# A change to a kernel

A Trainium2 kernel in raw Bass. Each change is traced through the code before it is run; then its result is given, and at the end why.

## The inputs

From the reference program:

~~~python
kernel_name = 'mk_decoder_postln_d1_seqx_r8_d7e14a'
~~~

The reference program's inputs, by name, type and shape:

~~~text
x: float32 [2, 512, 128]
ctx_1024: float32 [2, 154, 128]
L0_attn_wq: float32 [128, 128]
L0_attn_wk: float32 [128, 128]
L0_attn_wv: float32 [128, 128]
L0_attn_in_proj_w: float32 [384, 128]
L0_attn_in_proj_b: float32 [384]
L0_attn_out_w: float32 [128, 128]
L0_attn_out_b: float32 [128]
L0_xattn_Wq: float32 [128, 128]
L0_xattn_bq: float32 [128]
L0_xattn_Wk: float32 [128, 128]
L0_xattn_bk: float32 [128]
L0_xattn_Wv: float32 [128, 128]
L0_xattn_bv: float32 [128]
L0_xattn_Wo: float32 [128, 128]
L0_xattn_bo: float32 [128]
L0_ffn_wg: float32 [8, 128]
L0_ffn_w1: float32 [8, 256, 128]
L0_ffn_w3: float32 [8, 256, 128]
L0_ffn_w2: float32 [8, 128, 256]
~~~

## The kernel

This version passes the check below. Parts that the changes do not touch are left out, as marked.

~~~python
import numpy as np
import concourse.bass as bass
from concourse import mybir
from contextlib import ExitStack
FP32 = mybir.dt.float32
BF16 = mybir.dt.bfloat16
FP32R = mybir.dt.float32r
U32 = mybir.dt.uint32
ALU = mybir.AluOpType
ACT = mybir.ActivationFunctionType
AX = mybir.AxisListType
B, S, D = 2, 512, 128
SC = 154
H, HD = 16, 8
G = 4
NG = H // G
QT = S // 128
E, I = 8, 256
FT = E * I // 128
WC = 4
PARTS = 3
ROWS = PARTS * PARTS * HD
KR = 96
SCP = 160
TAIL = SC - 128
NEG = -1e30
SCALE = float(np.float32(HD) ** np.float32(-0.5))
EPS = 1e-5
NU = 2 * B * NG
W_A = {n: i for i, n in enumerate(["wq", "wk", "wv", "iq", "iqs", "ik", "iks", "iv", "ivs", "out"])}
W_X = {n: i for i, n in enumerate(["q", "qs", "k", "ks", "v", "o"])}
C_CA, C_SA, C_CQ, C_SQ = 0, S, 2 * S, 3 * S
C_CK, C_SK = 4 * S, 4 * S + SC
C_ID = 4 * S + 2 * SC
C_IOTA = C_ID + 128
C_POW = C_IOTA + E
NC32 = C_POW + QT
H_ID, H_MA, H_MB, H_SEL = 0, 128, 256, 384
NC16 = H_SEL + E * 128
def unit(u):
    return u // (B * NG), u // NG % B, u % NG
def a_banks(u):
    if unit(u)[0] == 0:
        out = []
        for i in range(QT):
            n = min(G, QT // (i + 1)) if i < 2 else 1
            for j in range(0, G, n):
                out.append(([(i, j + k) for k in range(n)], 128 * (i + 1)))
        return out
    blocks = [(i, j) for i in range(QT) for j in range(G)]
    return [(blocks[k:k + 3], SC) for k in range(0, QT * G, 3)]
def b_banks(u):
    if unit(u)[0] == 0:
        out = [[(0, j, 0)] for j in range(G)]
        out += [[(1, j, 0), (3, j, S - 128)] for j in range(G)]
        out += [[(2, j, 0), (2, j + 1, 256)] for j in range(0, G, 2)]
        return out
    return [[(0, j, 0)] for j in range(G)] + [[(1, None, 0)]]
def masks(u, kt):
    return 2 * QT * u + {0: 2, 1: 4, 3: 6, 2: 8}[kt]
def a_base(u):
    return sum(len(a_banks(v)) for v in range(u))
def b_base(u):
    return sum(len(b_banks(v)) for v in range(u))
P = dict(second=3.0, pace=4.0, ctx=40.0, gap=8.0, stack=6.0, mt=1.5, b=8.0, bc=6.0, pv=1.0,
         w1=65.0, w3=115.0, w2=60.0, wlead=9.0, wstep=6.0, ln=3.0, cq=1.5,
         cq2=2.0, rows=1.5, ont=1.5, op=1.5, xt=2.0, wt=8.0, last=0.45)
def make_plan():
    items = []
    n = [0]
    def at(t, kind, *args):
        items.append((t, n[0], kind, args))
        n[0] += 1
    for b in range(B):
        t = -20.0 if b == 0 else P["second"]
        d = 1.0 if b == 0 else P["pace"]
        at(t, "U", b, "q")
        at(t + d, "U", b, "k")
        at(t + 2 * d, "H", b, "q")
        at(t + 3 * d, "H", b, "k")
        at(t + 3 * d + 0.1, "SPLIT", b, "q"); at(t + 3 * d + 0.2, "SPLIT", b, "k")
        for g in range(NG):
            at(t + 3 * d + 0.3 + P["rows"] * g, "STACK", 0, b, g)
        at(t + 4 * d, "U", b, "v")
        at(t + 5 * d, "VH", b)
    at(-13.7, "TAIL")
    at(P["ctx"], "CK")
    at(P["ctx"] + 0.1, "STACKCK")
    at(P["ctx"] + 1, "CV")
    start, bt_end, stacked = 0.0, 0.0, {}
    for u in range(NU):
        st, b, g = unit(u)
        na = len(a_banks(u))
        nb = len(b_banks(u))
        if st == 1 and g == 0:
            start = max(start + (P["gap"] if b == 0 else 0), stacked[b] + P["stack"])
        width = max(na, nb)
        for k in range(na):
            at(start + k, "A", u, k)
        at(start + na + P["mt"], "MT", u)
        bt = max(start + na + (P["b"] if st == 0 else P["bc"]), bt_end)
        bt_end = bt + width
        step = width / nb
        for k in range(nb):
# ... lines 105 to 117 left out
        at(bt + width + P["pv"] + 1.5, "POC", u)
        at(bt + width + P["pv"] + 3, "OT", u)
        if g == NG - 1:
            c = P["last"] if u == NU - 1 else 1.0
            t = bt + width + P["pv"] + 3 + c * P["ont"]
            at(t, "ONT", st, b)
            t += c * P["op"]
            at(t, "OP", st, b)
            at(t + 0.1, "LN", st, b)
            t += c * P["ln"]
            at(t, "LNX", st, b)
            t += c * P["xt"]
            at(t, "XT", st, b)
            t += c * P["cq"]
            if st == 0:
                at(t, "CQ", b)
                at(t + P["cq2"], "CQ2", b)
# ... lines 135 to 137 left out
                stacked[b] = t + 2 * P["cq2"]
            else:
                at(t, "LG", b)
                at(t + c * 0.7, "GATE", b)
                at(t + c * P["wt"], "WT", b)
        if u == NU - 1:
            end = bt + width + P["pv"] + 2
        start += width
    at(P["w2"], "W2")
    for c in range(2 * WC):
        t = (P["w1"] if c < WC else P["w3"]) + P["wstep"] * (c % WC)
        at(t - P["wlead"], "WD", c)
        at(t, "WS", c)
    for b in range(B):
        for e in range(E):
            at(end + FT * b + 2 * e - 1.6, "BC", b, e)
        for f in range(FT):
            at(end + FT * b + f, "F1", b, f)
            at(end + FT * b + f + 2.6, "F2", b, f)
        t = end + FT * (b + 1) + 2
        at(t, "YE", b)
        at(t + 0.1, "YT", b)
        at(t + 0.2, "LN", 2, b)
        at(t + 0.25, "LNX", 2, b)
        at(t + 0.3, "OUT", b)
    items.sort(key=lambda x: (x[0], x[1]))
    return [(kind, args) for _, _, kind, args in items]
PLAN = make_plan()
JOBS = {"U": 1, "H": 1, "VH": 1, "CK": 2, "CV": 1, "MT": 1, "OT": 1, "ONT": 1, "OP": 1, "XT": 1,
        "CQ": 2, "LG": 1, "WT": 1, "BC": 1, "YT": 1}
def job_numbers():
    numbers, n = {}, 0
    for item in PLAN:
        if item[0] in JOBS:
            numbers[item] = n
            n += JOBS[item[0]]
    return numbers
JOB = job_numbers()
def layer_kernel(nc, xt_d, x_d, ctxt_d, wa_d, wx_d, wg_d, bcol_d, brow_d, c32_d, c16_d, tail_d, w1_d, w3_d, w2_d, out_d):
    scr_q = nc.dram_tensor("scr_q", [2 * B, NG, PARTS, 32, S], BF16, kind="Internal").ap()
    scr_k = nc.dram_tensor("scr_k", [B, NG, PARTS, 32, S], BF16, kind="Internal").ap()
    scr_c = nc.dram_tensor("scr_c", [B, NG, PARTS, 32, SCP], BF16, kind="Internal").ap()
    ctx = ExitStack()
    with ctx:
        def sb(name, shape, dt=FP32):
            return ctx.enter_context(nc.sbuf_tensor(name, shape, dt))
        def sem(name):
            return ctx.enter_context(nc.semaphore(name))
# ... lines 186 to 198 left out
        for b in range(B):
            early = nc.sbuf_tensor(f"kst{b}", [KR, H, S], BF16)
            kst.append(early.__enter__())
            early.__exit__(None, None, None)
            wparts.append([sb(f"w{2 * b + 1}{p}", [128, FT * 128], FP32R) for p in ("high", "low")])
        kstc = sb("kstc", [KR, B, H, SCP], BF16)
        early = nc.sbuf_tensor("ab", [128, 2, 2, S], FP32)
        ab = early.__enter__()
        early.__exit__(None, None, None)
        x_high = sb("x_high", [128, B, S], FP32R)
        x_low = sb("x_low", [128, B, S], FP32R)
# ... lines 210 to 212 left out
        early = nc.sbuf_tensor("v0", [128, QT, H, 32], FP32)
        v_sb = [early.__enter__()]
        early.__exit__(None, None, None)
        w2 = sb("w2", [128, FT * 128])
# ... lines 217 to 224 left out
        early = nc.sbuf_tensor("prob_more", [128, 2, 5 * S], FP32)
        prob_more = early.__enter__()
        early.__exit__(None, None, None)
        silu = sb("silu", [128, 2, S])
        gated = sb("gated", [128, 2, S])
        wbc = sb("wbc", [128, 2, S])
        hid = sb("hid", [128, 4, S])
        stage = sb("stage", [128, 2, FT * 128 // WC])
        po_sb = sb("po_sb", [128, 2, S])
# ... lines 234 to 249 left out
        psA = [ctx.enter_context(nc.psum_tensor(f"psA{i}", [128, 512], FP32)) for i in range(2)]
        psB = [ctx.enter_context(nc.psum_tensor(f"psB{i}", [128, 512], FP32)) for i in range(2)]
        psO = [ctx.enter_context(nc.psum_tensor(f"psO{i}", [128, 512], FP32)) for i in range(2)]
        psJ = [ctx.enter_context(nc.psum_tensor(f"psJ{i}", [128, 512], FP32)) for i in range(2)]
# ... lines 254 to 270 left out
        s_sw = [sem(f"s_sw{i}") for i in range(7)]
        s_st = [[sem(f"s_st{a}_{g}") for g in range(NG)] for a in range(2 * B)]
        s_ck = sem("s_ck")
        s_a = sem("s_a")
        s_ar = sem("s_ar")
        s_mp = sem("s_mp")
        s_mr = [sem("s_mr0"), sem("s_mr1")]
        s_b = sem("s_b")
        s_e = sem("s_e")
        s_mk = sem("s_mk")
        s_pv = sem("s_pv")
        s_po = sem("s_po")
# ... lines 283 to 291 left out
        s_wl = sem("s_wl")
        s_xh = sem("s_xh")
        s_sg = sem("s_sg")
        s_h1 = sem("s_h1")
        s_h3 = sem("s_h3")
        s_si = sem("s_si")
        s_gg = sem("s_gg")
        s_y = sem("s_y")
        s_yT = sem("s_yT")
        s_out = sem("s_out")
        s_dve = sem("s_dve")
        s_pool = sem("s_pool")
        block = ctx.enter_context(nc.Block())
        def job_done(eng, *item):
            n = JOB[(item[0], item[1:])] + JOBS[item[0]] - 1
            eng.wait_ge(j_done[n % 2], n // 2 + 1)
        def wait_stacks(eng, st, b, g):
            eng.wait_ge(s_st[2 * st + b][g], 16 * (PARTS + 1 if st == 0 else PARTS))
            if st == 0:
                eng.wait_ge(s_tail[b], 16 * 2)
            else:
                eng.wait_ge(s_ck, 16 * B * PARTS)
                eng.wait_ge(s_tail[B], 16 * B)
        def prob_at(u, kt, j):
            if unit(u)[0] == 0:
                half = (prob, prob_more)[j // 2]
                base = j % 2 * 1280 + [0, 512, 1024, 896][kt]
                return half[:, u % 2, base:base + S - 128 * kt]
            n = j if kt == 0 else G
            return prob[:, u % 2, n * S:(n + 1) * S]
        @block.sync
        def _(sp):
            def tails(b):
                sp.dma_start(qst[ROWS:KR, b, :, :],
                             bass.AP(tail_d.tensor, 0, [[2 * S, KR - ROWS], [0, H], [1, S]])).then_inc(s_tail[b], 16)
                sp.dma_start(kst[b][ROWS:KR, :, :],
                             bass.AP(tail_d.tensor, S, [[2 * S, KR - ROWS], [0, H], [1, S]])).then_inc(s_tail[b], 16)
# ... lines 329 to 333 left out
            def q_rows(st, b, g):
                for a in range(PARTS):
                    off = (((2 * st + b) * NG + g) * PARTS + a) * 32 * S
                    sp.dma_start(qst[PARTS * HD * a:PARTS * HD * (a + 1), b, G * g:G * g + G, :],
                                 bass.AP(scr_q.tensor, off, [[0, PARTS], [G * S, HD], [1, G * S]])
                                 ).then_inc(s_st[2 * st + b][g], 16)
            def k_rows(b, g):
                off = (b * NG + g) * PARTS * 32 * S
                sp.dma_start(kst[b][0:ROWS, G * g:G * g + G, :],
                             bass.AP(scr_k.tensor, off, [[0, PARTS], [G * S, PARTS * HD], [1, G * S]])
                             ).then_inc(s_st[b][g], 16)
            for kind, args in PLAN:
# ... lines 346 to 380 left out
                elif kind == "STACK":
                    _, b, g = args
                    if g == 0:
                        for a, ready in enumerate((s_cp1, s_cp2, s_cp3)):
                            sp.wait_ge(ready, b + 2)
                            sp.dma_start(scr_q[2 + b][:, a, :, :], part[:, b, a, :]).then_inc(s_sw[5 + b], 16)
                        sp.wait_ge(s_e, b_base(NG * (b + 1)))
                        sp.dma_start(qst[ROWS:ROWS + PARTS, b, :, :],
                                     bass.AP(tail_d.tensor, 0, [[2 * S, PARTS], [0, H], [1, S]])).then_inc(s_sw[5 + b], 16)
                        sp.wait_ge(s_sw[5 + b], 16 * (PARTS + 1))
                    q_rows(1, b, g)
                elif kind == "WD":
# ... lines 393 to 406 left out
        def _(pool):
            steps = [0]
            def link(ins):
                steps[0] += 1
                ins.then_inc(s_pool, 1)
                pool.wait_ge(s_pool, steps[0])
# ... lines 413 to 430 left out
            for kind, args in PLAN:
                if kind == "A":
                    u, k = args
                    if k < len(a_banks(u)) - 1:
                        continue
                    p = u % 2
                    pool.wait_ge(s_ar, a_base(u + 1))
                    if u >= 2:
                        job_done(pool, "MT", u - 2)
                    link(nc.gpsimd.tensor_copy(mpart[:, p, :, 0, :], negm[:, p, :, :]))
# ... lines 441 to 443 left out
                                            ALU.subtract).then_inc(s_mp, 1)
                elif kind == "MK":
                    u, kt = args
                    need = {0: 4, 1: 8, 3: 8, 2: 10}[kt]
                    pool.wait_ge(s_e, b_base(u) + need)
                    base = [0, 512, 1024, 896][kt]
                    for half in (prob, prob_more):
                        diag = half[:, u % 2, :].rearrange("p (j c) -> p j c", j=2)[:, :, base:base + 128]
# ... lines 452 to 459 left out
                elif kind == "F1":
                    b, f = args
                    n = FT * b + f
                    pool.wait_ge(s_si, n + 1)
                    job_done(pool, "BC", b, f // 2)
                    if n >= 2:
                        pool.wait_ge(s_gg, n - 1)
                    nc.gpsimd.tensor_tensor(gated[:, n % 2, :], silu[:, n % 2, :], wbc[:, (E * b + f // 2) % 2, :],
                                            ALU.mult).then_inc(s_sg, 1)
                elif kind == "LN":
                    st, b = args
# ... lines 471 to 475 left out
        def _(pe):
            def bank(n):
                if n >= 2:
                    pe.wait_ge(j_done[n % 2], n // 2)
                return psJ[n % 2]
            for item in PLAN:
                kind, args = item
                if kind == "U":
                    b, w = args
# ... lines 485 to 527 left out
                elif kind == "A":
# ... lines 529 to 531 left out
                        wait_stacks(pe, st, b, g)
                        if u == 0:
                            pe.wait_ge(s_in[1], 16 * 6)
                    n = a_base(u) + k
                    if n >= 2:
                        pe.wait_ge(s_ar, n - 1)
                    ps = psA[n % 2]
                    blocks, width = a_banks(u)[k]
                    for m, (i, j) in enumerate(blocks):
                        h = G * g + j
# ... lines 542 to 558 left out
                elif kind == "B":
                    u, k = args
                    st, b, g = unit(u)
                    if k == 0:
                        pe.wait_ge(s_mr[u % 2], 16 * (u // 2 + 1))
                    n = b_base(u) + k
                    if n >= 2:
                        pe.wait_ge(s_e, n - 1)
                    ps = psB[n % 2]
                    blocks = b_banks(u)[k]
                    if st == 0:
                        for m, (kt, j, c) in enumerate(blocks):
# ... lines 571 to 578 left out
                    else:
                        for j in range(G):
                            h = G * g + j
                            last = nc.tensor.matmul(ps[32 * j:32 * j + 32, :], kstc[:, b, h, 128:SCP], qst[:, b, h, :],
                                                    start=True, stop=True)
                        last.then_inc(s_b, 1)
                elif kind == "PV":
                    u, kt = args
                    st, b, g = unit(u)
                    po = psO[u % 2]
                    if kt == 0:
                        if st == 0 and g == 0:
                            job_done(pe, "VH", b)
                        if st == 1 and b == 0 and g == 0:
                            job_done(pe, "CV")
                        if u >= 2:
                            pe.wait_ge(s_po, u - 1)
                    if st == 0:
                        pe.wait_ge(s_mk, masks(u, kt))
                    else:
                        pe.wait_ge(s_e, b_base(u) + 4 + kt)
                    if st == 0:
                        for j in range(G):
                            last = nc.tensor.matmul(po[32 * j:32 * j + 32, 128 * kt:S], v_sb[b][:, kt, G * g + j, :],
# ... lines 603 to 668 left out
                elif kind == "F1":
                    b, f = args
                    n = FT * b + f
                    cols = slice(128 * f, 128 * f + 128)
                    if n == 0:
                        pe.wait_ge(s_wl, 2 * WC)
                    if n < 2:
                        pe.wait_ge(s_ar, a_base(NU))
                        pe.wait_ge(s_e, b_base(NU))
                    if f == 0:
                        job_done(pe, "XT", 1, b)
                    for w, ps, done in ((0, psA, s_h1), (1, psB, s_h3)):
                        if n >= 2:
                            pe.wait_ge((s_si, s_gg)[w], n - 1)
                        high, low = wparts[w]
                        nc.tensor.matmul(ps[n % 2][:, :], high[:, cols], x_high[:, b, :], start=True, stop=False)
                        nc.tensor.matmul(ps[n % 2][:, :], high[:, cols], x_low[:, b, :], start=False, stop=False)
                        nc.tensor.matmul(ps[n % 2][:, :], low[:, cols], x_high[:, b, :], start=False, stop=True).then_inc(done, 1)
                elif kind == "F2":
                    b, f = args
                    n = FT * b + f
                    if f == 0:
                        pe.wait_ge(s_po, NU)
                        pe.wait_ge(s_w2, 16)
                    pe.wait_ge(s_gg, n + 1)
                    nc.tensor.matmul(psO[b][:, :], w2[:, 128 * f:128 * f + 128], hid[:, n % 4, :], start=f == 0,
                                     stop=f == FT - 1).then_inc(s_y, 1)
                elif kind == "YT":
                    b, = args
# ... lines 698 to 703 left out
        def _(act):
            def bank(n):
                act.wait_ge(j_full, n + 1)
                return psJ[n % 2]
            def free(n, ins):
                ins.then_inc(j_done[n % 2], 1)
# ... lines 710 to 717 left out
            for item in PLAN:
                kind, args = item
                if kind == "H":
# ... lines 721 to 725 left out
                    if n >= 2:
                        act.wait_ge(s_sw[n - 2], 16 * PARTS)
                    nc.scalar.activation(part[:, n % 2, 0, :], ps[:, :], ACT.Identity, bias=bcol[:, n % 2:n % 2 + 1]).then_inc(s_p1, 1)
                    job_done(act, "H", b, w)
                    nc.scalar.activation(part[:, n % 2, 1, :], rest[:, n % 2, :], ACT.Copy).then_inc(s_p2, 1)
                elif kind == "CK":
                    act.wait_ge(s_cres, 1)
                    nc.scalar.activation(partc[:, 0, :, 0:SC], rest[:, 0, 0:B * SC].rearrange("p (b t) -> p b t", b=B),
                                         ACT.Copy).then_inc(s_cp1, 1)
                    act.wait_ge(s_cres, 2)
                    nc.scalar.activation(partc[:, 1, :, 0:SC], rest[:, 1, 0:B * SC].rearrange("p (b t) -> p b t", b=B),
                                         ACT.Copy).then_inc(s_cp2, 1)
                elif kind == "CQ":
                    b, = args
# ... lines 740 to 757 left out
                elif kind == "B":
                    u, k = args
                    st, b, g = unit(u)
                    n = b_base(u) + k
                    if k == 0 and u >= 2:
                        act.wait_ge(s_pv, u - 1)
                    act.wait_ge(s_b, n + 1)
                    ps = psB[n % 2]
                    if st == 0:
# ... lines 767 to 776 left out
                    else:
                        kt, j, _ = b_banks(u)[k][0]
                        dst, src = prob_at(u, kt, j), ps[:, :]
                    nc.scalar.activation(dst, src, ACT.Exp, scale=SCALE).then_inc(s_e, 1)
                elif kind == "POC":
                    u, = args
                    act.wait_ge(s_pv, u + 1)
                    if u >= 2:
                        job_done(act, "OT", u - 2)
                    nc.scalar.activation(po_sb[:, u % 2, :], psO[u % 2][:, :], ACT.Copy).then_inc(s_po, 1)
                elif kind == "ONT":
                    st, b = args
                    ps = bank(JOB[item])
# ... lines 790 to 800 left out
                elif kind == "WS":
                    c, = args
                    cols = slice(c % WC * (FT * 128 // WC), (c % WC + 1) * (FT * 128 // WC))
                    act.wait_ge(s_wd[c % 2], 16 * (c // 2 + 1))
                    act.wait_ge(s_e, b_base(NG * (c // WC + 1)))
                    nc.scalar.activation(wparts[c // WC][0][:, cols], stage[:, c % 2, :], ACT.Copy).then_inc(s_wh, 1)
                elif kind == "BC":
                    b, e = args
                    n = E * b + e
                    if n == 0:
                        act.wait_ge(s_pv, B * NG)
                    if n >= 2:
                        act.wait_ge(s_sg, 2 * (n - 1))
                    ps = bank(JOB[item])
                    free(JOB[item], nc.scalar.activation(wbc[:, n % 2, :], ps[:, :], ACT.Copy))
                elif kind == "WT":
                    b, = args
                    ps = bank(JOB[item])
                    if b == 0:
                        act.wait_ge(s_sw[6], 16 * (PARTS + 1))
                    free(JOB[item], nc.scalar.activation(gT[:, b, :], ps[0:PARTS * E, 0:256].bitcast(BF16), ACT.Copy))
                elif kind == "GATE":
                    b, = args
                    act.wait_ge(s_gd, b + 1)
                    nc.scalar.activation(gsm[:, 3, :], gsm[:, 2, :], ACT.Exp).then_inc(s_ge, 1)
                elif kind == "F1":
                    b, f = args
                    n = FT * b + f
                    act.wait_ge(s_h1, n + 1)
                    if n >= 2:
                        act.wait_ge(s_sg, n - 1)
                    nc.scalar.activation(silu[:, n % 2, :], psA[n % 2][:, :], ACT.Silu).then_inc(s_si, 1)
                elif kind == "YE":
                    b, = args
                    act.wait_ge(s_y, FT * (b + 1))
                    if b == 1:
                        job_done(act, "YT", 0)
                    nc.scalar.activation(yT, psO[b][:, :], ACT.Copy).then_inc(s_yT, 1)
        @block.vector
        def _(dve):
            steps = [0]
            def link(ins):
                steps[0] += 1
                ins.then_inc(s_dve, 1)
                dve.wait_ge(s_dve, steps[0])
            def bank(n):
                dve.wait_ge(j_full, n + 1)
                return psJ[n % 2]
            def free(n, ins):
                ins.then_inc(j_done[n % 2], 1)
            for item in PLAN:
# ... lines 852 to 863 left out
                elif kind == "H":
# ... lines 865 to 867 left out
                    dve.wait_ge(s_p1, n + 1)
                    nc.vector.scalar_tensor_tensor(out=rest[:, n % 2, :], in0=ps[:, :], scalar=bcol[:, n % 2:n % 2 + 1],
                                                   in1=part[:, n % 2, 0, :], op0=ALU.add, op1=ALU.subtract).then_inc(j_done[JOB[item] % 2], 1)
                    job_done(dve, *("H", b, w))
                    dve.wait_ge(s_p2, n + 1)
                    nc.vector.tensor_tensor(part[:, n % 2, 2, :], rest[:, n % 2, :], part[:, n % 2, 1, :], ALU.subtract).then_inc(s_p3, 1)
                elif kind == "VH":
# ... lines 875 to 881 left out
                elif kind == "CK":
# ... lines 883 to 892 left out
                    dve.wait_ge(j_done[n % 2], n // 2 + 1)
                    dve.wait_ge(j_done[(n + 1) % 2], (n + 1) // 2 + 1)
                    nc.vector.tensor_tensor(rest[:, 0, 0:B * SC], rest[:, 0, 0:B * SC], rest[:, 1, 0:B * SC], ALU.add).then_inc(s_cres, 1)
                    dve.wait_ge(s_cres, 1)
                    dve.wait_ge(s_cp1, 1)
                    dve.wait_ge(s_zero, 1)
                    nc.vector.tensor_tensor(tw(rest[:, 1, 0:B * SC]), tw(rest[:, 0, 0:B * SC]), partc[:, 0, :, 0:SC], ALU.subtract).then_inc(s_cres, 1)
                    dve.wait_ge(s_cres, 2)
                    dve.wait_ge(s_cp2, 1)
                    nc.vector.tensor_tensor(partc[:, 2, :, 0:SC], tw(rest[:, 1, 0:B * SC]), partc[:, 1, :, 0:SC], ALU.subtract).then_inc(s_cp3, 1)
                elif kind == "CV":
                    ps = bank(JOB[item])
# ... lines 905 to 914 left out
                    free(JOB[item], last)
                elif kind == "A":
                    u, k = args
                    n = a_base(u) + k
                    blocks, width = a_banks(u)[k]
                    dve.wait_ge(s_a, n + 1)
                    if k == 0 and u >= 2:
                        dve.wait_ge(s_mp, u - 1)
                    nb = len(blocks)
                    c = blocks[0][0] * G + blocks[0][1]
                    nc.vector.tensor_reduce(negm[:, u % 2, :, :].rearrange("p i j -> p (i j)")[:, c:c + nb],
                                            psA[n % 2][:, 0:nb * width].rearrange("p (m w) -> p m w", m=nb), AX.X, ALU.max,
                                            negate=True).then_inc(s_ar, 1)
                elif kind == "OT":
                    u, = args
                    st, b, g = unit(u)
# ... lines 931 to 1026 left out
                elif kind == "F1":
                    b, f = args
                    n = FT * b + f
                    dve.wait_ge(s_sg, n + 1)
                    dve.wait_ge(s_h3, n + 1)
                    if n >= 4:
                        dve.wait_ge(s_y, n - 3)
                    nc.vector.tensor_tensor(hid[:, n % 4, :], psB[n % 2][:, :], gated[:, n % 2, :], ALU.mult).then_inc(s_gg, 1)
_ATTN_Q = [8 * (4 * (p // 32) + p % 4) + p % 32 // 4 for p in range(128)]
def constants():
    f = np.float32
    i = np.arange(D // 2, dtype=f)
    theta = (10000.0 ** (-2.0 * (i.astype(np.float64) - 1.0) / D)).astype(f)
    ang = np.arange(S, dtype=f)[:, None] * theta[None, :]
    c, s = np.cos(ang).astype(f), np.sin(ang).astype(f)
    c32 = np.zeros((128, NC32), f)
    c32[:, C_CA:C_CA + S] = np.repeat(c, 2, axis=1).T
    sa = np.repeat(s, 2, axis=1).T.copy()
    sa[0::2] *= -1
    c32[:, C_SA:C_SA + S] = sa
    inv = (1.0 / 10000.0 ** (np.arange(0, HD, 2, dtype=np.float64) / HD)).astype(f)
    dim = np.arange(128) % 32 // 4
    sign = np.where(dim < HD // 2, -1, 1).astype(f)[:, None]
    for n, cc, cs in ((S, C_CQ, C_SQ), (SC, C_CK, C_SK)):
        t = np.arange(n, dtype=f)
        fr = np.outer(f(10.0) * (t / f(n)), inv).astype(f)
        c32[:, cc:cc + n] = np.cos(fr).astype(f).T[dim % (HD // 2)]
        c32[:, cs:cs + n] = np.sin(fr).astype(f).T[dim % (HD // 2)] * sign
    c32[:, C_ID:C_ID + 128] = np.eye(128)
    c32[:, C_IOTA:C_IOTA + E] = np.arange(E)
    c32[:, C_POW:C_POW + QT] = -0.5
    bf = np.dtype("bfloat16")
    c16 = np.zeros((128, NC16), f)
    c16[:, H_ID:H_ID + 128] = np.eye(128)
    q, k = np.arange(128)[:, None], np.arange(128)[None, :]
    c16[:, H_MA:H_MA + 128] = np.where(k > q, NEG, 0)
    c16[:, H_MB:H_MB + 128] = np.where(q > k, NEG, 0)
    for e in range(E):
        for a in range(PARTS):
            c16[E * a + e, H_SEL + 128 * e:H_SEL + 128 * e + 128] = 1
    tail = np.zeros((KR - ROWS, 2, S), f)
    tail[:PARTS, 1] = 1
    tailc = np.zeros((KR - ROWS, SCP), f)
    tailc[:PARTS, :SC] = 1
    return c32, c16.astype(bf), np.concatenate([tail.ravel(), tailc.ravel()]).astype(bf)
def kernel(**inputs):
# ... lines 1073 to 1096 left out
    args = [nc.dram_tensor(k + "_dram", v.shape, mybir.dt.from_np(v.dtype), kind="ExternalInput").ap() for k, v in arrays.items()]
    out = nc.dram_tensor("out_dram", (B, S, D), FP32, kind="ExternalOutput").ap()
# ... lines 1099 to 1102 left out
~~~

## The check

Each version is built for the chip and then run in the instruction-level simulator with its race detector on. The run must end, and the outputs must be finite and agree with the reference within bounds. A version can fail by a data race, a semaphore race, a deadlock, NaN or inf, wrong values, a read of memory that it has not written, or a refusal by the build. The simulator fills memory that was never written with NaN and refuses most reads of bytes that still belong to an earlier tile.

## Change 1, to the kernel above

~~~diff
--- before.py
+++ after.py
@@ -56,15 +56,17 @@
         out += [[(2, j, 0), (2, j + 1, 256)] for j in range(0, G, 2)]
         return out
     return [[(0, j, 0)] for j in range(G)] + [[(1, None, 0)]]
+def po_bank(u):
+    return u % 2 if u < NU - NG else 1
 def masks(u, kt):
     return 2 * QT * u + {0: 2, 1: 4, 3: 6, 2: 8}[kt]
 def a_base(u):
     return sum(len(a_banks(v)) for v in range(u))
 def b_base(u):
     return sum(len(b_banks(v)) for v in range(u))
-P = dict(second=3.0, pace=4.0, ctx=40.0, gap=8.0, stack=6.0, mt=1.5, b=8.0, bc=6.0, pv=1.0,
-         w1=65.0, w3=115.0, w2=60.0, wlead=9.0, wstep=6.0, ln=3.0, cq=1.5,
-         cq2=2.0, rows=1.5, ont=1.5, op=1.5, xt=2.0, wt=8.0, last=0.45)
+P = dict(second=1.5, pace=4.2, h2=1.0, ctx=27.6, gap=2.0, stack=8.0, mt=2.0, b=8.5, bc=9.0, pv=1.0,
+         w1=63.0, w3=105.0, w2=60.0, wlead=9.0, wstep=5.0, ln=3.0, cq=1.7, cq2=2.0, rows=1.5, ont=1.5, op=1.5,
+         xt=2.0, wt=8.0, wide=9.0, mix=5.0, tile=2.7, ffn=1.0, hd=2.0, f2=6.0)
 def make_plan():
     items = []
     n = [0]
@@ -77,28 +79,33 @@
         at(t, "U", b, "q")
         at(t + d, "U", b, "k")
         at(t + 2 * d, "H", b, "q")
+        at(t + 2 * d + min(P["h2"], 0.9 * d), "H2", b, "q")
+        at(t + 2 * d + min(P["h2"], 0.9 * d), "SPLIT", b, "q")
         at(t + 3 * d, "H", b, "k")
-        at(t + 3 * d + 0.1, "SPLIT", b, "q"); at(t + 3 * d + 0.2, "SPLIT", b, "k")
+        at(t + 3 * d + min(P["h2"], 0.9 * d), "H2", b, "k")
+        at(t + 3 * d + min(P["h2"], 0.9 * d), "SPLIT", b, "k")
         for g in range(NG):
-            at(t + 3 * d + 0.3 + P["rows"] * g, "STACK", 0, b, g)
-        at(t + 4 * d, "U", b, "v")
+            at(t + 4 * d + 0.3 + P["rows"] * g, "STACK", 0, b, g)
+        at(t + 4 * d + 0.1, "U", b, "v")
         at(t + 5 * d, "VH", b)
     at(-13.7, "TAIL")
     at(P["ctx"], "CK")
-    at(P["ctx"] + 0.1, "STACKCK")
-    at(P["ctx"] + 1, "CV")
-    start, bt_end, stacked = 0.0, 0.0, {}
+    at(P["ctx"] + P["cq2"], "CK2")
+    at(P["ctx"] + 2 * P["cq2"], "CK3")
+    at(P["ctx"] + 2 * P["cq2"], "STACKCK")
+    at(P["ctx"] + 2 * P["cq2"] + 1, "CV")
+    start, bt_end, stacked, gates = 0.0, 0.0, {}, {}
     for u in range(NU):
         st, b, g = unit(u)
         na = len(a_banks(u))
         nb = len(b_banks(u))
         if st == 1 and g == 0:
             start = max(start + (P["gap"] if b == 0 else 0), stacked[b] + P["stack"])
-        width = max(na, nb)
+        width = P["wide"] if u >= NU - NG else max(na, nb)
         for k in range(na):
-            at(start + k, "A", u, k)
-        at(start + na + P["mt"], "MT", u)
-        bt = max(start + na + (P["b"] if st == 0 else P["bc"]), bt_end)
+            at(start + k * width / na, "A", u, k)
+        at(start + width + P["mt"], "MT", u)
+        bt = max(start + width + (P["b"] if st == 0 else P["bc"]), bt_end)
         bt_end = bt + width
         step = width / nb
         for k in range(nb):
@@ -118,17 +125,16 @@
         at(bt + width + P["pv"] + 1.5, "POC", u)
         at(bt + width + P["pv"] + 3, "OT", u)
         if g == NG - 1:
-            c = P["last"] if u == NU - 1 else 1.0
-            t = bt + width + P["pv"] + 3 + c * P["ont"]
+            t = bt + width + P["pv"] + 3 + P["ont"]
             at(t, "ONT", st, b)
-            t += c * P["op"]
+            t += P["op"]
             at(t, "OP", st, b)
             at(t + 0.1, "LN", st, b)
-            t += c * P["ln"]
+            t += P["ln"]
             at(t, "LNX", st, b)
-            t += c * P["xt"]
+            t += P["xt"]
             at(t, "XT", st, b)
-            t += c * P["cq"]
+            t += P["cq"]
             if st == 0:
                 at(t, "CQ", b)
                 at(t + P["cq2"], "CQ2", b)
@@ -138,8 +144,9 @@
                 stacked[b] = t + 2 * P["cq2"]
             else:
                 at(t, "LG", b)
-                at(t + c * 0.7, "GATE", b)
-                at(t + c * P["wt"], "WT", b)
+                at(t + 0.7, "GATE", b)
+                at(t + P["wt"], "WT", b)
+                gates[b] = t + P["wt"]
         if u == NU - 1:
             end = bt + width + P["pv"] + 2
         start += width
@@ -148,31 +155,40 @@
         t = (P["w1"] if c < WC else P["w3"]) + P["wstep"] * (c % WC)
         at(t - P["wlead"], "WD", c)
         at(t, "WS", c)
+    t = gates[0] + P["ffn"]
     for b in range(B):
-        for e in range(E):
-            at(end + FT * b + 2 * e - 1.6, "BC", b, e)
+        t = max(t, gates[b] + P["ffn"])
         for f in range(FT):
-            at(end + FT * b + f, "F1", b, f)
-            at(end + FT * b + f + 2.6, "F2", b, f)
-        t = end + FT * (b + 1) + 2
-        at(t, "YE", b)
-        at(t + 0.1, "YT", b)
-        at(t + 0.2, "LN", 2, b)
-        at(t + 0.25, "LNX", 2, b)
-        at(t + 0.3, "OUT", b)
+            if f % (FT // E) == 0:
+                at(t - 1.0, "BC", b, f // (FT // E))
+            at(t, "F1", b, f)
+            at(t + P["hd"], "HD", b, f)
+            at(t + P["f2"], "F2", b, f)
+            t += P["mix"] if t < end else P["tile"]
+        y = t + P["f2"] - P["tile"] + 0.1
+        at(y, "YE", b)
+        at(y + 1.5, "YT", b)
+        at(y + 1.6, "LN", 2, b)
+        at(y + 3.0, "LNX", 2, b)
+        at(y + 3.1, "OUT", b)
     items.sort(key=lambda x: (x[0], x[1]))
     return [(kind, args) for _, _, kind, args in items]
 PLAN = make_plan()
-JOBS = {"U": 1, "H": 1, "VH": 1, "CK": 2, "CV": 1, "MT": 1, "OT": 1, "ONT": 1, "OP": 1, "XT": 1,
-        "CQ": 2, "LG": 1, "WT": 1, "BC": 1, "YT": 1}
-def job_numbers():
+RINGS = {
+    "J": {"U": 1, "H": 1, "VH": 1, "CK": 2, "CV": 1, "MT": 1, "OT": 1, "ONT": 1, "OP": 1, "XT": 1,
+          "CQ": 2, "LG": 1, "WT": 1, "BC": 1, "YT": 1},
+    "A": {"A": 1, "F1": 1},
+    "B": {"B": 1, "F1": 1},
+}
+def fill_numbers(kinds):
     numbers, n = {}, 0
     for item in PLAN:
-        if item[0] in JOBS:
+        if item[0] in kinds:
             numbers[item] = n
-            n += JOBS[item[0]]
+            n += kinds[item[0]]
     return numbers
-JOB = job_numbers()
+FILL = {ring: fill_numbers(kinds) for ring, kinds in RINGS.items()}
+JOB = FILL["J"]
 def layer_kernel(nc, xt_d, x_d, ctxt_d, wa_d, wx_d, wg_d, bcol_d, brow_d, c32_d, c16_d, tail_d, w1_d, w3_d, w2_d, out_d):
     scr_q = nc.dram_tensor("scr_q", [2 * B, NG, PARTS, 32, S], BF16, kind="Internal").ap()
     scr_k = nc.dram_tensor("scr_k", [B, NG, PARTS, 32, S], BF16, kind="Internal").ap()
@@ -272,11 +288,11 @@
         s_st = [[sem(f"s_st{a}_{g}") for g in range(NG)] for a in range(2 * B)]
         s_ck = sem("s_ck")
         s_a = sem("s_a")
-        s_ar = sem("s_ar")
+        a_done = [sem("a_done0"), sem("a_done1")]
         s_mp = sem("s_mp")
         s_mr = [sem("s_mr0"), sem("s_mr1")]
         s_b = sem("s_b")
-        s_e = sem("s_e")
+        b_done = [sem("b_done0"), sem("b_done1")]
         s_mk = sem("s_mk")
         s_pv = sem("s_pv")
         s_po = sem("s_po")
@@ -292,10 +308,7 @@
         s_wl = sem("s_wl")
         s_xh = sem("s_xh")
         s_sg = sem("s_sg")
-        s_h1 = sem("s_h1")
-        s_h3 = sem("s_h3")
-        s_si = sem("s_si")
-        s_gg = sem("s_gg")
+        s_th = sem("s_th")
         s_y = sem("s_y")
         s_yT = sem("s_yT")
         s_out = sem("s_out")
@@ -303,8 +316,18 @@
         s_pool = sem("s_pool")
         block = ctx.enter_context(nc.Block())
         def job_done(eng, *item):
-            n = JOB[(item[0], item[1:])] + JOBS[item[0]] - 1
+            n = JOB[(item[0], item[1:])] + RINGS["J"][item[0]] - 1
             eng.wait_ge(j_done[n % 2], n // 2 + 1)
+        def fill_done(eng, ring, items):
+            done = a_done if ring == "A" else b_done
+            last = {}
+            for item in items:
+                n = FILL[ring][item]
+                last[n % 2] = max(last.get(n % 2, 0), n // 2 + 1)
+            for parity, count in sorted(last.items()):
+                eng.wait_ge(done[parity], count)
+        def exps_done(eng, u, banks):
+            fill_done(eng, "B", [("B", (u, k)) for k in banks])
         def wait_stacks(eng, st, b, g):
             eng.wait_ge(s_st[2 * st + b][g], 16 * (PARTS + 1 if st == 0 else PARTS))
             if st == 0:
@@ -384,7 +407,7 @@
                         for a, ready in enumerate((s_cp1, s_cp2, s_cp3)):
                             sp.wait_ge(ready, b + 2)
                             sp.dma_start(scr_q[2 + b][:, a, :, :], part[:, b, a, :]).then_inc(s_sw[5 + b], 16)
-                        sp.wait_ge(s_e, b_base(NG * (b + 1)))
+                        exps_done(sp, NG * (b + 1) - 1, range(len(b_banks(0))))
                         sp.dma_start(qst[ROWS:ROWS + PARTS, b, :, :],
                                      bass.AP(tail_d.tensor, 0, [[2 * S, PARTS], [0, H], [1, S]])).then_inc(s_sw[5 + b], 16)
                         sp.wait_ge(s_sw[5 + b], 16 * (PARTS + 1))
@@ -434,7 +457,7 @@
                     if k < len(a_banks(u)) - 1:
                         continue
                     p = u % 2
-                    pool.wait_ge(s_ar, a_base(u + 1))
+                    fill_done(pool, "A", [("A", (u, i)) for i in range(k + 1)])
                     if u >= 2:
                         job_done(pool, "MT", u - 2)
                     link(nc.gpsimd.tensor_copy(mpart[:, p, :, 0, :], negm[:, p, :, :]))
@@ -444,8 +467,7 @@
                                             ALU.subtract).then_inc(s_mp, 1)
                 elif kind == "MK":
                     u, kt = args
-                    need = {0: 4, 1: 8, 3: 8, 2: 10}[kt]
-                    pool.wait_ge(s_e, b_base(u) + need)
+                    exps_done(pool, u, {0: range(4), 1: range(4, 8), 3: range(4, 8), 2: range(8, 10)}[kt])
                     base = [0, 512, 1024, 896][kt]
                     for half in (prob, prob_more):
                         diag = half[:, u % 2, :].rearrange("p (j c) -> p j c", j=2)[:, :, base:base + 128]
@@ -460,10 +482,10 @@
                 elif kind == "F1":
                     b, f = args
                     n = FT * b + f
-                    pool.wait_ge(s_si, n + 1)
+                    fill_done(pool, "A", [("F1", (b, f))])
                     job_done(pool, "BC", b, f // 2)
                     if n >= 2:
-                        pool.wait_ge(s_gg, n - 1)
+                        fill_done(pool, "B", [("F1", divmod(n - 2, FT))])
                     nc.gpsimd.tensor_tensor(gated[:, n % 2, :], silu[:, n % 2, :], wbc[:, (E * b + f // 2) % 2, :],
                                             ALU.mult).then_inc(s_sg, 1)
                 elif kind == "LN":
@@ -478,6 +500,12 @@
                 if n >= 2:
                     pe.wait_ge(j_done[n % 2], n // 2)
                 return psJ[n % 2]
+            def ring_bank(ring, item):
+                n = FILL[ring][item]
+                banks, done = (psA, a_done) if ring == "A" else (psB, b_done)
+                if n >= 2:
+                    pe.wait_ge(done[n % 2], n // 2)
+                return banks[n % 2]
             for item in PLAN:
                 kind, args = item
                 if kind == "U":
@@ -532,10 +560,7 @@
                         wait_stacks(pe, st, b, g)
                         if u == 0:
                             pe.wait_ge(s_in[1], 16 * 6)
-                    n = a_base(u) + k
-                    if n >= 2:
-                        pe.wait_ge(s_ar, n - 1)
-                    ps = psA[n % 2]
+                    ps = ring_bank("A", item)
                     blocks, width = a_banks(u)[k]
                     for m, (i, j) in enumerate(blocks):
                         h = G * g + j
@@ -561,10 +586,7 @@
                     st, b, g = unit(u)
                     if k == 0:
                         pe.wait_ge(s_mr[u % 2], 16 * (u // 2 + 1))
-                    n = b_base(u) + k
-                    if n >= 2:
-                        pe.wait_ge(s_e, n - 1)
-                    ps = psB[n % 2]
+                    ps = ring_bank("B", item)
                     blocks = b_banks(u)[k]
                     if st == 0:
                         for m, (kt, j, c) in enumerate(blocks):
@@ -585,18 +607,18 @@
                 elif kind == "PV":
                     u, kt = args
                     st, b, g = unit(u)
-                    po = psO[u % 2]
+                    po = psO[po_bank(u)]
                     if kt == 0:
                         if st == 0 and g == 0:
                             job_done(pe, "VH", b)
                         if st == 1 and b == 0 and g == 0:
                             job_done(pe, "CV")
                         if u >= 2:
-                            pe.wait_ge(s_po, u - 1)
+                            pe.wait_ge(s_po, u - 1 if u < NU - NG else u)
                     if st == 0:
                         pe.wait_ge(s_mk, masks(u, kt))
                     else:
-                        pe.wait_ge(s_e, b_base(u) + 4 + kt)
+                        exps_done(pe, u, range(4) if kt == 0 else [4])
                     if st == 0:
                         for j in range(G):
                             last = nc.tensor.matmul(po[32 * j:32 * j + 32, 128 * kt:S], v_sb[b][:, kt, G * g + j, :],
@@ -672,25 +694,21 @@
                     cols = slice(128 * f, 128 * f + 128)
                     if n == 0:
                         pe.wait_ge(s_wl, 2 * WC)
-                    if n < 2:
-                        pe.wait_ge(s_ar, a_base(NU))
-                        pe.wait_ge(s_e, b_base(NU))
                     if f == 0:
                         job_done(pe, "XT", 1, b)
-                    for w, ps, done in ((0, psA, s_h1), (1, psB, s_h3)):
-                        if n >= 2:
-                            pe.wait_ge((s_si, s_gg)[w], n - 1)
+                    for w, ring, full in ((0, "A", s_a), (1, "B", s_b)):
+                        ps = ring_bank(ring, item)
                         high, low = wparts[w]
-                        nc.tensor.matmul(ps[n % 2][:, :], high[:, cols], x_high[:, b, :], start=True, stop=False)
-                        nc.tensor.matmul(ps[n % 2][:, :], high[:, cols], x_low[:, b, :], start=False, stop=False)
-                        nc.tensor.matmul(ps[n % 2][:, :], low[:, cols], x_high[:, b, :], start=False, stop=True).then_inc(done, 1)
+                        nc.tensor.matmul(ps[:, :], high[:, cols], x_high[:, b, :], start=True, stop=False)
+                        nc.tensor.matmul(ps[:, :], high[:, cols], x_low[:, b, :], start=False, stop=False)
+                        nc.tensor.matmul(ps[:, :], low[:, cols], x_high[:, b, :], start=False, stop=True).then_inc(full, 1)
                 elif kind == "F2":
                     b, f = args
                     n = FT * b + f
                     if f == 0:
-                        pe.wait_ge(s_po, NU)
+                        pe.wait_ge(s_po, NU - NG - 1 if b == 0 else NU)
                         pe.wait_ge(s_w2, 16)
-                    pe.wait_ge(s_gg, n + 1)
+                    fill_done(pe, "B", [("F1", (b, f))])
                     nc.tensor.matmul(psO[b][:, :], w2[:, 128 * f:128 * f + 128], hid[:, n % 4, :], start=f == 0,
                                      stop=f == FT - 1).then_inc(s_y, 1)
                 elif kind == "YT":
@@ -726,12 +744,16 @@
                     if n >= 2:
                         act.wait_ge(s_sw[n - 2], 16 * PARTS)
                     nc.scalar.activation(part[:, n % 2, 0, :], ps[:, :], ACT.Identity, bias=bcol[:, n % 2:n % 2 + 1]).then_inc(s_p1, 1)
+                elif kind == "H2":
+                    b, w = args
+                    n = 2 * b + (w == "k")
                     job_done(act, "H", b, w)
                     nc.scalar.activation(part[:, n % 2, 1, :], rest[:, n % 2, :], ACT.Copy).then_inc(s_p2, 1)
                 elif kind == "CK":
                     act.wait_ge(s_cres, 1)
                     nc.scalar.activation(partc[:, 0, :, 0:SC], rest[:, 0, 0:B * SC].rearrange("p (b t) -> p b t", b=B),
                                          ACT.Copy).then_inc(s_cp1, 1)
+                elif kind == "CK2":
                     act.wait_ge(s_cres, 2)
                     nc.scalar.activation(partc[:, 1, :, 0:SC], rest[:, 1, 0:B * SC].rearrange("p (b t) -> p b t", b=B),
                                          ACT.Copy).then_inc(s_cp2, 1)
@@ -758,7 +780,7 @@
                 elif kind == "B":
                     u, k = args
                     st, b, g = unit(u)
-                    n = b_base(u) + k
+                    n = FILL["B"][item]
                     if k == 0 and u >= 2:
                         act.wait_ge(s_pv, u - 1)
                     act.wait_ge(s_b, n + 1)
@@ -777,13 +799,13 @@
                     else:
                         kt, j, _ = b_banks(u)[k][0]
                         dst, src = prob_at(u, kt, j), ps[:, :]
-                    nc.scalar.activation(dst, src, ACT.Exp, scale=SCALE).then_inc(s_e, 1)
+                    nc.scalar.activation(dst, src, ACT.Exp, scale=SCALE).then_inc(b_done[n % 2], 1)
                 elif kind == "POC":
                     u, = args
                     act.wait_ge(s_pv, u + 1)
                     if u >= 2:
                         job_done(act, "OT", u - 2)
-                    nc.scalar.activation(po_sb[:, u % 2, :], psO[u % 2][:, :], ACT.Copy).then_inc(s_po, 1)
+                    nc.scalar.activation(po_sb[:, u % 2, :], psO[po_bank(u)][:, :], ACT.Copy).then_inc(s_po, 1)
                 elif kind == "ONT":
                     st, b = args
                     ps = bank(JOB[item])
@@ -802,7 +824,7 @@
                     c, = args
                     cols = slice(c % WC * (FT * 128 // WC), (c % WC + 1) * (FT * 128 // WC))
                     act.wait_ge(s_wd[c % 2], 16 * (c // 2 + 1))
-                    act.wait_ge(s_e, b_base(NG * (c // WC + 1)))
+                    exps_done(act, NG * (c // WC + 1) - 1, range(len(b_banks(0))))
                     nc.scalar.activation(wparts[c // WC][0][:, cols], stage[:, c % 2, :], ACT.Copy).then_inc(s_wh, 1)
                 elif kind == "BC":
                     b, e = args
@@ -812,12 +834,12 @@
                     if n >= 2:
                         act.wait_ge(s_sg, 2 * (n - 1))
                     ps = bank(JOB[item])
-                    free(JOB[item], nc.scalar.activation(wbc[:, n % 2, :], ps[:, :], ACT.Copy))
+                    free(JOB[item], nc.scalar.activation(wbc[:, n % 2, :], ps[:, :], ACT.Copy, scale=0.5))
                 elif kind == "WT":
                     b, = args
                     ps = bank(JOB[item])
                     if b == 0:
-                        act.wait_ge(s_sw[6], 16 * (PARTS + 1))
+                        act.wait_ge(s_sw[5], 16 * (PARTS + 1))
                     free(JOB[item], nc.scalar.activation(gT[:, b, :], ps[0:PARTS * E, 0:256].bitcast(BF16), ACT.Copy))
                 elif kind == "GATE":
                     b, = args
@@ -826,10 +848,11 @@
                 elif kind == "F1":
                     b, f = args
                     n = FT * b + f
-                    act.wait_ge(s_h1, n + 1)
+                    a = FILL["A"][item]
+                    act.wait_ge(s_a, a + 1)
                     if n >= 2:
                         act.wait_ge(s_sg, n - 1)
-                    nc.scalar.activation(silu[:, n % 2, :], psA[n % 2][:, :], ACT.Silu).then_inc(s_si, 1)
+                    nc.scalar.activation(silu[:, n % 2, :], psA[a % 2][:, :], ACT.Tanh, scale=0.5).then_inc(s_th, 1)
                 elif kind == "YE":
                     b, = args
                     act.wait_ge(s_y, FT * (b + 1))
@@ -868,7 +891,9 @@
                     dve.wait_ge(s_p1, n + 1)
                     nc.vector.scalar_tensor_tensor(out=rest[:, n % 2, :], in0=ps[:, :], scalar=bcol[:, n % 2:n % 2 + 1],
                                                    in1=part[:, n % 2, 0, :], op0=ALU.add, op1=ALU.subtract).then_inc(j_done[JOB[item] % 2], 1)
-                    job_done(dve, *("H", b, w))
+                elif kind == "H2":
+                    b, w = args
+                    n = 2 * b + (w == "k")
                     dve.wait_ge(s_p2, n + 1)
                     nc.vector.tensor_tensor(part[:, n % 2, 2, :], rest[:, n % 2, :], part[:, n % 2, 1, :], ALU.subtract).then_inc(s_p3, 1)
                 elif kind == "VH":
@@ -893,10 +918,14 @@
                     dve.wait_ge(j_done[n % 2], n // 2 + 1)
                     dve.wait_ge(j_done[(n + 1) % 2], (n + 1) // 2 + 1)
                     nc.vector.tensor_tensor(rest[:, 0, 0:B * SC], rest[:, 0, 0:B * SC], rest[:, 1, 0:B * SC], ALU.add).then_inc(s_cres, 1)
+                elif kind == "CK2":
+                    tw = lambda x: x.rearrange("p (b t) -> p b t", b=B)
                     dve.wait_ge(s_cres, 1)
                     dve.wait_ge(s_cp1, 1)
                     dve.wait_ge(s_zero, 1)
                     nc.vector.tensor_tensor(tw(rest[:, 1, 0:B * SC]), tw(rest[:, 0, 0:B * SC]), partc[:, 0, :, 0:SC], ALU.subtract).then_inc(s_cres, 1)
+                elif kind == "CK3":
+                    tw = lambda x: x.rearrange("p (b t) -> p b t", b=B)
                     dve.wait_ge(s_cres, 2)
                     dve.wait_ge(s_cp2, 1)
                     nc.vector.tensor_tensor(partc[:, 2, :, 0:SC], tw(rest[:, 1, 0:B * SC]), partc[:, 1, :, 0:SC], ALU.subtract).then_inc(s_cp3, 1)
@@ -915,7 +944,7 @@
                     free(JOB[item], last)
                 elif kind == "A":
                     u, k = args
-                    n = a_base(u) + k
+                    n = FILL["A"][item]
                     blocks, width = a_banks(u)[k]
                     dve.wait_ge(s_a, n + 1)
                     if k == 0 and u >= 2:
@@ -924,7 +953,7 @@
                     c = blocks[0][0] * G + blocks[0][1]
                     nc.vector.tensor_reduce(negm[:, u % 2, :, :].rearrange("p i j -> p (i j)")[:, c:c + nb],
                                             psA[n % 2][:, 0:nb * width].rearrange("p (m w) -> p m w", m=nb), AX.X, ALU.max,
-                                            negate=True).then_inc(s_ar, 1)
+                                            negate=True).then_inc(a_done[n % 2], 1)
                 elif kind == "OT":
                     u, = args
                     st, b, g = unit(u)
@@ -1027,11 +1056,19 @@
                 elif kind == "F1":
                     b, f = args
                     n = FT * b + f
+                    a = FILL["A"][item]
+                    dve.wait_ge(s_th, n + 1)
+                    nc.vector.scalar_tensor_tensor(out=silu[:, n % 2, :], in0=silu[:, n % 2, :], scalar=1.0, in1=psA[a % 2][:, :],
+                                                   op0=ALU.add, op1=ALU.mult).then_inc(a_done[a % 2], 1)
+                elif kind == "HD":
+                    b, f = args
+                    n = FT * b + f
+                    h = FILL["B"][("F1", (b, f))]
+                    dve.wait_ge(s_b, h + 1)
                     dve.wait_ge(s_sg, n + 1)
-                    dve.wait_ge(s_h3, n + 1)
                     if n >= 4:
                         dve.wait_ge(s_y, n - 3)
-                    nc.vector.tensor_tensor(hid[:, n % 4, :], psB[n % 2][:, :], gated[:, n % 2, :], ALU.mult).then_inc(s_gg, 1)
+                    nc.vector.tensor_tensor(hid[:, n % 4, :], psB[h % 2][:, :], gated[:, n % 2, :], ALU.mult).then_inc(b_done[h % 2], 1)
 _ATTN_Q = [8 * (4 * (p // 32) + p % 4) + p % 32 // 4 for p in range(128)]
 def constants():
     f = np.float32
~~~

### Trace

1. The diff in order.
 - `po_bank`: `psO` bank choice, bank 1 for u >= 12.
 - `P`: new pacing, among it `b=8.5`, `w1=63.0`, `w3=105.0`, `wstep=5.0`.
 - `make_plan`: H split into H/H2, CK into CK/CK2/CK3, `width` 9 for the last four units, F1/HD/F2 mixed with attention.
 - `RINGS`/`FILL`: fill numbers for `psJ`, `psA`, `psB`.
 - Semaphores: `s_ar` becomes `a_done[2]`, `s_e` becomes `b_done[2]`; `s_h1`, `s_h3`, `s_si`, `s_gg` go and `s_th` comes.
 - Helpers `fill_done`, `exps_done`, `ring_bank`, used by sp, pool, pe and act.
 - PV and F2 waits on `s_po`; WS wait on exps; BC scale 0.5; WT wait moved to `s_sw[5]`.
 - F1: Tanh on act, `scalar_tensor_tensor` on dve; HD writes `hid`.

2. Ring counts. PE takes fill n only after `done[n % 2] >= n // 2`, so same-parity releases follow one another even when act (B) and dve (HD) both increment `b_done`. `s_a` and `s_b` rise once per printed F1 fill, in PLAN order on PE, and the readers wait for fill number + 1. The wait values are unambiguous.

3. New arithmetic. silu(x) = x(1+tanh(x/2))/2. Act writes tanh(0.5x), dve computes (t+1)*x with one PSUM and one SBUF input, and `wbc` carries the 0.5. Pool waits for `a_done` of the F1 fill, so it sees the finished value. `silu[n%2]` is rewritten after `s_sg >= n-1`, `gated[n%2]` after HD n-2, `hid[n%4]` after `s_y >= n-3`. Values and slots agree.

4. `psO`. Units 12..15 use bank 1; PV(12) waits `s_po >= 12`, so unit 11 (bank 1) has been copied out. F2 of batch 0 uses bank 0 and waits for 11 copies, units 0..10, the last bank-0 unit being 10. F2 of batch 1 waits for 16. Closed.

5. Does early F1 overwrite `prob_more`? It holds 2*2560*4 = 20480 bytes; silu, gated, wbc and hid take 4096+4096+4096+8192 = 20480. BC n=0 waits `s_pv >= 8`, which covers every stage-0 PV, and silu follows it on act's FIFO. Stage 1 uses only `prob`. Closed by `act.wait_ge(s_pv, B * NG)`.

6. H2 and CK2/CK3. Act's H2 waits for job H; dve's H2 waits `s_p2`, which act raises afterwards. With d=1, H q is at -18, H2 q at -17.1 and H k at -17, in that order. CK (27.6), CK2 (29.6) and CK3 (31.6) keep their `s_cres` and `s_cp` chain.

7. WT with `s_sw[5]` in place of `s_sw[6]`. Where `gT` lies is in left-out lines. Even so, PE's A(12,0) comes before WT(0) and waits on `s_st[3][0]`, raised by DMAs that sp issues only after `s_sw[6]` is full. The dropped wait is therefore implied through `j_full`.

8. Plan times for the units. `a_banks` in stage 0 gives 1+2+4+4 = 11 and `b_banks` gives 4+4+2 = 10, so `width` is 11. Starts are 0, 11, ..., 77. u0: bt = 0+11+8.5 = 19.5. u3: start 33, bt 52.5, bt_end 63.5. u7: start 77, bt = max(77+11+8.5, 96.5) = 96.5, bt_end 107.5. `step` = 11/10 = 1.1. The line that places the B items is left out; they fall at bt + 1.1(k + 1) - 0.7.

9. Could B fills jam against HD on PE? u12: start 133.2, bt 151.2; later units have bt 160.2, 169.2, 178.2, each with step 1.8. `gates[0]` = 153.2, so F1 comes at 154.2, 159.2, 164.2, 169.2, ... with HD 2.0 later. A jam needs two B fills after F1 and before HD. At 154.2 only 155.9 falls between; at 159.2 only 159.5; at 164.2 only 164.9. At 169.2 only B(14,0) at 170.3 falls between. At 174.2 and 184.2 there is one each; at 179.2 there are two, 179.3 and 181.1, so B(15,1) on PE waits for the HD at 181.2. No jam: that HD does not wait for B(15,1).

10. The WS wait. Act runs `exps_done(act, NG * (c // WC + 1) - 1, range(len(b_banks(0))))`. The first trip c=0 is at w1 = 63 and needs unit 3, banks 0..9; the last is B(3,9) at 52.5+11-0.7 = 62.8. It is already issued on act, so this one closes, by 0.2.

11. Middle trip c=4: time `w3` + 0 = 105.0, unit 4*2-1 = 7, banks 0..9. Unit 7's fills are 70..79, as no F1 fill comes earlier. B(7,7) is at 104.6, B(7,8) at 105.7, B(7,9) at 106.8. `fill_done` asks for `b_done[0] >= 40` and `b_done[1] >= 40`.

12. Who makes the 40th increments? Fill 78 (even) and fill 79 (odd) are both released by `nc.scalar.activation(dst, src, ACT.Exp, scale=SCALE).then_inc(b_done[n % 2], 1)`, on act itself. Act walks PLAN in order, so both exps sit behind WS(4). When act reaches WS(4), each count can be at most 39. No other engine raises them before the first F1 fill's HD, and PE's F1 comes much later behind `s_wl`, which needs the weights. Act waits for its own later instructions for ever.

13. Did the old pacing escape this? With `b=8.0`, unit 7 had bt = 96 and its last B at 106.3, while `w3` was 115. The old wait `b_base(8)` = 80 was then met by earlier act instructions. Moving `w3` to 105 and `b` to 8.5 reverses the order. The Trainium skill's PSUM page says the ScalarE queue is strict FIFO, so a later exp cannot overtake the blocked one.

14. Weighing. The rings, aliases, `psO` and arithmetic hold on the printed lines. The stall at WS(4) does not depend on engine speed, only on PLAN order, and it comes long before any output. The one reserve is the unprinted B placement, on which 105.7 and 106.8 rest. The forecast is a deadlock, with act stuck at WS(4), after which PE stalls on `b_done` and the rest follow.

Verdict before the run: it deadlocks (chance of passing: 5 in 100).

### Result

The version deadlocked.

~~~text
DeadlockException: Deadlock detected!
simulate(): machine quiescent with 38 timeline(s) still parked — deadlock:
  Core 0: ACT waits for DVE, DVE waits for PE, PE waits for PL, PL waits for ACT.
  Core 0: ACT is stuck at I-2811 (EventSemaphore, just before kernel.py:828): b_done0 (Sem154) is 39 and must be >= 40. DVE I-3680 (TensorTensor, kernel.py:1071) would add 1, but comes 101 instructions after I-3514, where DVE is stuck; 36 more instructions 
~~~

## Trying a fix

Steps 11 and 12 found it: ACT's wait in WS(4) wants `b_done0` at 40, holds 39, and fill 78, its own later exp, is the 40th. `w3=105.0` sets this off. WS(4) must follow B(7,9); moving `w3` keeps the guard on the weight store.

~~~diff
--- before.py
+++ after.py
@@ -66,5 +66,5 @@
     return sum(len(b_banks(v)) for v in range(u))
 P = dict(second=1.5, pace=4.2, h2=1.0, ctx=27.6, gap=2.0, stack=8.0, mt=2.0, b=8.5, bc=9.0, pv=1.0,
-         w1=63.0, w3=105.0, w2=60.0, wlead=9.0, wstep=5.0, ln=3.0, cq=1.7, cq2=2.0, rows=1.5, ont=1.5, op=1.5,
+         w1=63.0, w3=107.0, w2=60.0, wlead=9.0, wstep=5.0, ln=3.0, cq=1.7, cq2=2.0, rows=1.5, ont=1.5, op=1.5,
          xt=2.0, wt=8.0, wide=9.0, mix=5.0, tile=2.7, ffn=1.0, hd=2.0, f2=6.0)
 def make_plan():
~~~

B(7,8) and B(7,9) at 105.7 and 106.8 now precede WS(4) at 107, so both 40th increments come from earlier ACT work. WS(0) at 63 already follows 62.8. The WD items move by the same 2, and WD(6) at 108 still follows WS(4). F1 begins only at 154.2, well after WS(7) at 122. The risk is a second fault in the mixed tail, which the stopped run never reached. Chance of passing: 85 in 100.

The patched version passed the check.

The patched version passed, so the run bears out that WS(4) at 107 clears the fault and that no second fault shows in the mixed tail; it was not run on a chip. The patch cures it and gives up 2 of the 10 plan units by which `w3` was moved up. "The WD items move by the same 2" holds for WD(4) to WD(7) only. The 105.7 and 106.8 rest on left-out B placement. WS(0), at 63 against 62.8, stays as tight.

## Why change 1 failed

The rule comes from the code: a wait can never end if its count cannot be reached without an increment attached to a later instruction of the same engine, or to one that is itself held up behind the wait. Here the other increments of `b_done0` are those of DVE's HD items, and the message shows DVE stuck 101 instructions before the one it names. The PSUM page's strict FIFO for ScalarE leaves no overtaking, so a chip would hang too (not run). In the passing kernel above, `w3=115.0` protected the same wait against a last exp at 106.3.

The trace in hindsight. The forecast was right. Steps 11 and 12 decided it: WS(4) at 105.0 before B(7,8) at 105.7, with "each count can be at most 39", which the message confirms for `b_done0`.

False in step 14: "PE stalls on `b_done`". The message says "PE waits for PL"; fills 78 and 79 need only 39 releases each, already made, so PE is likely held at a PV by `s_mk`.

Step 8, and with it steps 9 to 12, rested on the left-out placement of the B items. The value 39 settles that B(7,8) follows WS(4). Step 9's "No jam" is not tested by the failing run; the patched version leaves the lines and paces it used as they were, and it passed.

To carry over. When a change retimes a plan that every engine walks in order, compare each wait's item with the items that produce its increments on the same engine, first and later trips alike: WS(0) cleared by 0.2 while WS(4) did not.
